# A change to a kernel

A Trainium2 kernel in Tile for eight cores. Each change is traced through the code before it is run; then its result is given, and at the end why.

## The inputs

From the reference program:

~~~python
kernel_name = 'mk_sandwich_d1_jaxref_r4_2db92d'
_drawn_inputs = setup_float32
def setup_float32(seed: int=0):
    np.random.seed(seed)
    _w = jnp.asarray
    def _L0_attn_setup():
        import jax, jax.numpy as jnp
        import numpy as np
        DIM = 256
        EPS = 1e-05
        def _layernorm(x, w, b):
            mu = jnp.mean(x, axis=-1, keepdims=True)
            var = jnp.mean(jnp.square(x - mu), axis=-1, keepdims=True)
            return (x - mu) * jax.lax.rsqrt(var + EPS) * w + b
        key = jax.random.key(0)
        ks = jax.random.split(key, 7)
        C = DIM
        x = jax.random.normal(ks[0], (4, 1024, C), dtype=jnp.float32)
        norm_w = jnp.ones((C,), dtype=jnp.float32)
        norm_b = jnp.zeros((C,), dtype=jnp.float32)
        s = 1.0 / np.sqrt(C)
        qkv_w = jax.random.uniform(ks[1], (3 * C, C), dtype=jnp.float32, minval=-s, maxval=s)
        qkv_b = jax.random.uniform(ks[2], (3 * C,), dtype=jnp.float32, minval=-s, maxval=s)
        proj_w = jax.random.uniform(ks[3], (C, C), dtype=jnp.float32, minval=-s, maxval=s)
        proj_b = jax.random.uniform(ks[4], (C,), dtype=jnp.float32, minval=-s, maxval=s)
        return {'x': x, 'norm_w': norm_w, 'norm_b': norm_b, 'qkv_w': qkv_w, 'qkv_b': qkv_b, 'proj_w': proj_w, 'proj_b': proj_b}
    _L0_attn_in = _L0_attn_setup()
    def _L0_ffn_setup():
        import jax, jax.numpy as jnp
        import numpy as np
        B, M, D = (4, 512, 256)
        N, P = (64, 32)
        key = jax.random.key(0)
        k1, k2, k3, k4 = jax.random.split(key, 4)
        x = jax.random.normal(k1, (B, M, D), dtype=jnp.float32)
        phi = jax.random.normal(k2, (D, N, P), dtype=jnp.float32) * (1.0 / np.sqrt(D))
        W = jax.random.normal(k3, (N, D, D), dtype=jnp.float32) * (1.0 / np.sqrt(D))
        b = jax.random.normal(k4, (N, D), dtype=jnp.float32) * 0.01
        return {'x': x, 'phi': phi, 'W': W, 'b': b}
    _L0_ffn_in = _L0_ffn_setup()
    _d = {'L0_attn_x': _L0_attn_in['x'], 'L0_attn_norm_w': _L0_attn_in['norm_w'], 'L0_attn_norm_b': _L0_attn_in['norm_b'], 'L0_attn_qkv_w': _L0_attn_in['qkv_w'], 'L0_attn_qkv_b': _L0_attn_in['qkv_b'], 'L0_attn_proj_w': _L0_attn_in['proj_w'], 'L0_attn_proj_b': _L0_attn_in['proj_b'], 'L0_ffn_phi': _L0_ffn_in['phi'], 'L0_ffn_W': _L0_ffn_in['W'], 'L0_ffn_b': _L0_ffn_in['b']}
    _x0 = _d['L0_attn_x']
    _d['L0_attn_x'] = jax.random.normal(jax.random.fold_in(jax.random.key(0), 1), (2, 2048, 256), dtype=_x0.dtype)
    del _x0
    return _d
def setup_float32(seed=0):
    import zlib
    import numpy as np
    out = dict(_drawn_inputs(seed))
    spreads = {'L0_attn_norm_w': (1.0, 0.2), 'L0_attn_norm_b': (0.0, 0.1)}
    factors = {'L0_attn_proj_b': 8.0, 'L0_ffn_b': 8.0}
    for name, (base, spread) in spreads.items():
        noise = np.random.default_rng([zlib.crc32(name.encode()), seed]).standard_normal(out[name].shape)
        drawn = base * np.exp(spread * noise) if base else spread * noise
        out[name] = jnp.asarray(drawn.astype(out[name].dtype))
    for name, factor in factors.items():
        out[name] = (out[name] * factor).astype(out[name].dtype)
    return out
def setup_inputs():
    return {k: jnp.asarray(v).astype(jnp.bfloat16) for k, v in setup_float32(0).items()}
~~~

## The kernel

This version passes the check below.

~~~python
from contextlib import ExitStack
from concourse import bass, mybir
from concourse.replica_groups import get_cc_xor_peer_info
GROUPS = [list(range(8))]
EPS = 1e-5
LIMIT = (24.0 / 16.0) ** 2
def input_shard_spec():
    cores = ("core_a", "core_b", "hbm")
    return {
        "L0_attn_x": (None, cores, None),
        "L0_ffn_W": (cores, None, None),
        "L0_ffn_b": (cores, None),
    }
def kernel(tc, ins, outs):
    nc = tc.nc
    bf = mybir.dt.bfloat16
    f32 = mybir.dt.float32
    A = mybir.ActivationFunctionType
    O = mybir.AluOpType
    E = mybir.EngineType
    x_d = ins["L0_attn_x"]
    out = outs[0]
    V, S_, G, P = nc.vector, nc.scalar, nc.gpsimd, nc.tensor
    with ExitStack() as es:
        cp = es.enter_context(tc.sbuf_pool(name="cp", bufs=1))
        wp = es.enter_context(tc.sbuf_pool(name="wp", bufs=2))
        psum = es.enter_context(tc.tile_pool(name="psum", bufs=1, space=bass.MemoryType.PSUM))
        turns = {"a": 0, "b": 0, "y": 0}
        def ps(tag, shape, name, dt=None):
            n = {"a": 2, "b": 3, "y": 1}[tag]
            i = turns[tag] % n
            turns[tag] += 1
            return psum.tile(shape, dt or f32, name=name, tag=f"{tag}{i}")
        def T(name, shape, dt=bf):
            return cp.tile(shape, dt, name=name)
        es.enter_context(tc.manual_schedule(engines={E.PE, E.DVE, E.Activation, E.SP, E.Pool}))
        x = T("x", [128, 4, 256])
        nc.sync.dma_start(out=x[:, 0:2, :], in_=x_d[0].rearrange("(j p) f -> p j f", p=128))
        nc.scalar.dma_start(out=x[:, 2:4, :], in_=x_d[1].rearrange("(j p) f -> p j f", p=128))
        qkv = T("qkv", [128, 6, 256])
        qkv_d = ins["L0_attn_qkv_w"].rearrange("(t p) c -> p t c", p=128)
        w_bc = T("w_bc", [128, 256])
        b_bc = T("b_bc", [128, 256])
        nc.sync.dma_start(out=b_bc[:], in_=ins["L0_attn_norm_b"][:].unsqueeze(0).to_broadcast([128, 256]))
        nc.sync.dma_start(out=qkv[:, 4:6, :], in_=qkv_d[:, 4:6, :])
        nc.sync.dma_start(out=w_bc[:], in_=ins["L0_attn_norm_w"][:].unsqueeze(0).to_broadcast([128, 256]))
        nc.sync.dma_start(out=qkv[:, 0:4, :], in_=qkv_d[:, 0:4, :])
        pw = T("pw", [128, 2, 256])
        nc.sync.dma_start(out=pw[:], in_=ins["L0_attn_proj_w"].rearrange("(t p) c -> p t c", p=128))
        qbias = T("qbias", [128, 6])
        nc.sync.dma_start(out=qbias[:], in_=ins["L0_attn_qkv_b"].rearrange("(t p) -> p t", p=128))
        pbz = T("pbz", [128, 256])
        G.memset(pbz[:], 0.0)
        nc.sync.dma_start(out=pbz[127:128, :], in_=ins["L0_attn_proj_b"][:].unsqueeze(0))
        phi = [T(f"phi{k}", [128, 2048]) for k in range(2)]
        phi_d = ins["L0_ffn_phi"].rearrange("(k p) n q -> p k (n q)", p=128)
        W = [T(f"W{k}", [128, 4, 2, 256]) for k in range(2)]
        W_d = ins["L0_ffn_W"].rearrange("n (k p) e -> p n k e", p=128)
        yb = T("yb", [128, 2, 256])
        zero = T("zero", [128, 512])
        V.memset(zero[:], 0.0)
        epst = T("epst", [128, 1], f32)
        V.memset(epst[:], EPS)
        warm = T("warm", [128, 1], f32)
        S_.activation(warm[:], epst[:], A.Sqrt)
        ident = T("ident", [128, 128])
        nident = T("nident", [128, 128])
        for tile_, val in ((ident, 1.0), (nident, -1.0)):
            G.memset(tile_[:], 0.0)
            G.affine_select(out=tile_[:], in_=tile_[:], pattern=[[-1, 128]], base=0,
                            channel_multiplier=1, compare_op=O.not_equal, fill=val)
        fin = [T(f"fin{t}", [128, 8, 256]) for t in range(4)]
        V.memset(fin[0][:, 1:8, :], 0.0)
        V.memset(fin[1][:, 1:8, :], 0.0)
        ones = T("ones", [128, 1])
        V.memset(ones[:], 1.0)
        gs = [T(f"gs{b}", [128, 8, 64]) for b in range(2)]
        gr = [T(f"gr{b}", [128, 8, 64]) for b in range(2)]
        tsb = T("tsb", [64, 256])
        tall = T("tall", [128, 4, 256])
        sls = [T(f"sls{g}", [128, 8, 256]) for g in range(4)]
        slr = [T(f"slr{g}", [128, 8, 256]) for g in range(4)]
        ysb = [T(f"ysb{q}", [128, 2, 256]) for q in range(2)]
        ey = [T(f"ey{q}", [128, 8, 2, 258]) for q in range(2)]
        for q in range(2):
            G.memset(ey[q][:, :, :, 256:258], 1.0)
        so = [g[:] for g in gr] + [tall[:]] + [s[:] for s in slr] + [e[:] for e in ey] + [f[:] for f in fin]
        cc = es.enter_context(tc.collective(replica_groups=GROUPS, shared_outs=so, sems=13))
        sems = cc.sems
        def dummy(n):
            wps = ps("y", [128, 512], "wps")
            for i in range(n):
                P.matmul(wps[:], lhsT=zero[:, 0:128], rhs=zero[:], start=i == 0, stop=i == n - 1)
        st = T("st", [128, 4, 6], f32)
        mv = T("mv", [128, 4, 2], f32)
        vv = T("vv", [128, 4], f32)
        rsq = T("rsq", [128, 4], f32)
        xm = [T(f"xm{t}", [128, 256]) for t in range(4)]
        ru = [T(f"ru{t}", [128, 256]) for t in range(4)]
        dummy(9)
        for t in range(4):
            V.bn_stats(out=st[:, t, :], in_=x[:, t, :])
        for t in range(4):
            V.bn_aggr(out=mv[:, t, :], in_=st[:, t, :])
        V.tensor_scalar(out=vv[:], in0=mv[:, :, 1], scalar1=1.0 + EPS, scalar2=EPS * EPS, op0=O.mult, op1=O.add)
        V.reciprocal(out=rsq[:], in_=vv[:])
        for t in range(4):
            S_.activation(xm[t][:, 255:256], vv[:, t:t + 1], A.Sqrt)
        def center(t):
            V.tensor_scalar(out=xm[t][:, 0:255], in0=x[:, t, 0:255], scalar1=mv[:, t, 0:1], scalar2=None, op0=O.subtract)
        center(0)
        center(1)
        S_.activation(ru[0][:], xm[0][:], A.Identity, scale=rsq[:, 0:1])
        V.tensor_scalar(out=ru[1][:], in0=xm[1][:], scalar1=rsq[:, 1:2], scalar2=None, op0=O.mult)
        center(2)
        center(3)
        S_.activation(ru[2][:], xm[2][:], A.Identity, scale=rsq[:, 2:3])
        V.tensor_scalar(out=ru[3][:], in0=xm[3][:], scalar1=rsq[:, 3:4], scalar2=None, op0=O.mult)
        gp = []
        for h in range(2):
            tt = (2 * h, 2 * h + 1)
            g_ = ps("a", [128, 2, 256], "gp")
            gp.append(g_)
            for kc in range(2):
                for j in range(2):
                    P.matmul(g_[:, kc, :], lhsT=xm[tt[j]][:, kc * 128:kc * 128 + 128], rhs=ru[tt[j]][:],
                             start=j == 0, stop=j == 1)
        def gs_evac(b):
            S_.copy(out=gs[b][:].rearrange("p s (k j) -> p k s j", k=4),
                    in_=gp[b][:].rearrange("p k (c s j) -> p (k c) s j", c=2, s=8))
            inc = cc.remote_dma_broadcast_einops(gr[b][:], gs[b][:], remote_sem=sems[b], rearrange="R p S f -> S p R f")
            cc.wait_inc(sems[b], inc, acquire=[gr[b][:]])
        junk = T("junk", [128, 6, 256])
        cb = T("cb", [128, 6], f32)
        s255 = T("s255", [128, 6], f32)
        qw = T("qw", [128, 6, 256])
        wt = T("wt", [128, 6, 256])
        for o in (4, 5, 0, 1, 2, 3):
            G.tensor_tensor(out=junk[:, o, :], in0=qkv[:, o, :], in1=b_bc[:], op=O.mult)
        def cbsum(o):
            S_.activation(junk[:, o, :], junk[:, o, :], A.Identity, accum_out=cb[:, o:o + 1])
        def fold_w(a, b):
            V.tensor_tensor(out=qw[:, a:b, :], in0=qkv[:, a:b, :], in1=w_bc[:].unsqueeze(1).to_broadcast([128, b - a, 256]), op=O.mult)
        def fold_s(a, b):
            V.tensor_copy(out=s255[:, a:b], in_=qw[:, a:b, 255])
        def fold_x(a, b):
            for o in range(a, b):
                V.tensor_scalar(out=wt[:, o, 0:255], in0=qw[:, o, 0:255], scalar1=s255[:, o:o + 1], scalar2=None, op0=O.subtract)
        def col255(a, b):
            V.tensor_tensor(out=wt[:, a:b, 255], in0=cb[:, a:b], in1=qbias[:, a:b], op=O.add)
        ve = T("ve", [128, 4], f32)
        rho = T("rho", [128, 4], f32)
        rq = T("rq", [128, 4], f32)
        evv = T("evv", [128, 4], f32)
        diag = [T(f"diag{t}", [128, 128]) for t in range(4)]
        xc = [T(f"xc{t}", [128, 256]) for t in range(4)]
        pwT = T("pwT", [128, 2, 256])
        xmT = T("xmT", [128, 2, 512])
        Am = T("Am", [128, 2, 256])
        Qm = T("Qm", [128, 2, 256])
        ptp = ps("b", [128, 2, 256], "ptp", bf)
        utp = ps("b", [128, 2, 512], "utp", bf)
        gsum = T("gsum", [128, 2, 2, 32])
        g4 = [T(f"g4{b}", [128, 4, 64]) for b in range(2)]
        def gtree(b, k):
            if k == 0:
                V.tensor_tensor(out=g4[b][:], in0=gr[b][:, 0:4, :], in1=gr[b][:, 4:8, :], op=O.add)
            elif k == 1:
                V.tensor_tensor(out=g4[b][:, 0:2, :], in0=g4[b][:, 0:2, :], in1=g4[b][:, 2:4, :], op=O.add)
            else:
                V.tensor_tensor(out=gsum[:, :, b, :], in0=g4[b][:, 0, :].rearrange("p (k j) -> p k j", k=2),
                                in1=g4[b][:, 1, :].rearrange("p (k j) -> p k j", k=2), op=O.add)
        for oc in range(2):
            for ec in range(2):
                P.transpose(ptp[:, oc, ec * 128:ec * 128 + 128], pw[:, ec, oc * 128:oc * 128 + 128], ident[:])
        for kc in range(2):
            for t in range(4):
                P.transpose(utp[:, kc, t * 128:t * 128 + 128], xm[t][:, kc * 128:kc * 128 + 128], ident[:])
        fold_w(4, 6)
        V.tensor_scalar(out=ve[:], in0=mv[:, :, 1], scalar1=EPS, scalar2=None, op0=O.add)
        fold_s(4, 6)
        V.reciprocal(out=rq[:], in_=ve[:])
        gs_evac(0)
        gs_evac(1)
        fold_x(4, 6)
        cbsum(4)
        cbsum(5)
        V.tensor_copy(out=pwT[:], in_=ptp[:])
        V.tensor_tensor(out=rq[:], in0=rq[:], in1=vv[:], op=O.mult)
        S_.activation(rho[:], rq[:], A.Sqrt)
        for t in range(4):
            G.tensor_tensor(out=diag[t][:], in0=ident[:], in1=rho[:, t:t + 1].to_broadcast([128, 128]), op=O.mult)
        fold_w(0, 4)
        col255(4, 6)
        qp = ps("b", [128, 2, 256], "qp")
        for ic in range(2):
            for oc in range(2):
                P.matmul(qp[:, ic, :], lhsT=wt[:, 4 + oc, ic * 128:ic * 128 + 128], rhs=pwT[:, oc, :],
                         start=oc == 0, stop=oc == 1)
        S_.copy(out=xmT[:, 1, :], in_=utp[:, 1, :])
        cbsum(0)
        S_.copy(out=Qm[:], in_=qp[:])
        for o in range(1, 4):
            cbsum(o)
        S_.copy(out=xmT[:, 0, :], in_=utp[:, 0, :])
        nc.sync.dma_start(out=phi[0][:], in_=phi_d[:, 0, :])
        V.tensor_copy(out=phi[1][0:1, 0:1], in_=gs[1][0:1, 0, 0:1])
        nc.sync.dma_start(out=phi[1][:], in_=phi_d[:, 1, :])
        fold_s(0, 4)
        gtree(0, 0)
        fold_x(0, 1)
        gtree(0, 1)
        fold_x(1, 2)
        gtree(0, 2)
        gtree(1, 0)
        fold_x(2, 3)
        gtree(1, 1)
        fold_x(3, 4)
        gtree(1, 2)
        dummy(3)
        ops = {}
        for j in range(2):
            op_ = ps("a", [128, 2, 512], "op")
            for b in range(2):
                t = 2 * b + j
                ops[t] = op_[:, b, 0:256]
                P.matmul(ops[t], lhsT=diag[t][:], rhs=x[:, t, :], start=True, stop=False)
                P.matmul(ops[t], lhsT=xmT[:, 1, t * 128:t * 128 + 128], rhs=pbz[:], start=False, stop=False)
        tp = ps("b", [64, 256], "tp")
        for kc in range(2):
            P.matmul(tp[:], lhsT=gsum[:, kc].rearrange("p b j -> p (b j)"), rhs=Qm[:, kc, :], start=kc == 0, stop=kc == 1)
        col255(0, 4)
        V.tensor_copy(out=tsb[:], in_=tp[:])
        inc = 0
        for i in range(4):
            inc += cc.remote_dma_broadcast_einops(tall[:, i, :], tsb[16 * i:16 * i + 16, :], remote_sem=sems[2],
                                                  repeat="R p e -> S (R p) e")
        cc.wait_inc(sems[2], inc, acquire=[tall[:]])
        ap_ = ps("b", [128, 2, 256], "ap")
        for ic in range(2):
            for oc in range(2):
                P.matmul(ap_[:, ic, :], lhsT=wt[:, oc, ic * 128:ic * 128 + 128], rhs=wt[:, 2 + oc, :],
                         start=oc == 0, stop=oc == 1)
        S_.mul(out=Am[:], in_=ap_[:], mul=1.0 / 16.0)
        V.tensor_scalar(out=evv[:], in0=vv[:], scalar1=EPS, scalar2=None, op0=O.mult)
        for t in range(4):
            V.tensor_scalar(out=xc[t][:], in0=x[:, t, :], scalar1=mv[:, t, 0:1], scalar2=None, op0=O.subtract)
        sqp = [T(f"sqp{k}", [128, 2048]) for k in range(2)]
        for h in range(4):
            c = slice(512 * h, 512 * h + 512)
            G.tensor_tensor(out=sqp[1][:, c], in0=phi[1][:, c], in1=phi[1][:, c], op=O.mult)
        for t in range(2, 4):
            G.memset(fin[t][:, 1:8, :], 0.0)
        dummy(2)
        rps = [ps("b", [128, 512], f"rp{j}") for j in range(2)]
        Rm = [T(f"Rm{j}", [128, 512]) for j in range(2)]
        for jc in range(2):
            for ic in (1, 0):
                P.matmul(rps[jc][:], lhsT=Am[:, ic, jc * 128:jc * 128 + 128], rhs=xmT[:, ic, :], start=ic == 1, stop=ic == 0)
        S_.activation(sqp[0][:, 0:1024], phi[0][:, 0:1024], A.Square)
        S_.copy(out=Rm[0][:], in_=rps[0][:])
        V.tensor_copy(out=Rm[1][:], in_=rps[1][:])
        for k in range(2):
            V.tensor_copy(out=W[k][0:1, 0, 0, 0:1], in_=tsb[0:1, 0:1])
            nc.sync.dma_start(out=W[k][:], in_=W_d[:, 4 * k:4 * k + 4])
        for i in range(4):
            nc.sync.dma_start(out=yb[32 * i:32 * i + 32, :, :],
                              in_=ins["L0_ffn_b"][i::4, :].unsqueeze(0).to_broadcast([32, 2, 256]))
        def pair(ap, j):
            return ap.rearrange("p (b j) -> p j b", j=2)[:, j]
        x1 = [T(f"x1{t}", [128, 256]) for t in range(4)]
        z = [T(f"z{t}", [128, 256]) for t in range(4)]
        ac = [T(f"ac{t}", [128, 256]) for t in range(4)]
        junk3 = T("junk3", [128, 256])
        st2 = [T(f"st2{t}", [128, 6], f32) for t in range(4)]
        mv2 = [T(f"mv2{j}", [128, 2, 2], f32) for j in range(2)]
        small = {n: [T(f"{n}{j}", [128, 2], f32) for j in range(2)]
                 for n in ("v2", "rc2", "r2", "nma", "q", "qq", "lo", "cov", "v3", "sd3", "r3", "r23")}
        v2, rc2, r2, nma, q_, qq, lo, cov, v3, sdx, r3, r23 = small.values()
        dg3 = [T(f"dg3{t}", [128, 128]) for t in range(4)]
        dg23 = [T(f"dg23{t}", [128, 128]) for t in range(4)]
        zT = T("zT", [128, 2, 512])
        zd = [T(f"zd{j}", [128, 2, 128]) for j in range(2)]
        for t in (0, 2, 1, 3):
            for kc in range(2):
                P.matmul(ops[t], lhsT=Rm[kc][:, t * 128:t * 128 + 128], rhs=tall[:, 2 * (t // 2) + kc, :], start=False, stop=kc == 1)
        def stats2(j, b):
            V.bn_stats(out=st2[2 * b + j][:], in_=ops[2 * b + j])
        def cross(j, b):
            t = 2 * b + j
            V.scalar_tensor_tensor(out=junk3[:], in0=ops[t], scalar=2.0 / 256.0, in1=xc[t][:], op0=O.mult, op1=O.mult,
                                   accum_out=cov[j][:, b:b + 1])
        def aggr2(j, b):
            V.bn_aggr(out=mv2[j][:, b, :], in_=st2[2 * b + j][:])
        def var2(j):
            V.tensor_tensor(out=v2[j][:], in0=mv2[j][:, :, 1], in1=pair(evv[:], j), op=O.add)
            V.tensor_scalar(out=nma[j][:], in0=mv2[j][:, :, 0], scalar1=-1.0, scalar2=None, op0=O.mult)
            V.reciprocal(out=rc2[j][:], in_=v2[j][:])
            S_.activation(r2[j][:], rc2[j][:], A.Sqrt)
        def q2(j):
            V.tensor_tensor(out=q_[j][:], in0=mv2[j][:, :, 1], in1=rc2[j][:], op=O.mult)
        def q3(j):
            V.tensor_tensor(out=qq[j][:], in0=q_[j][:], in1=pair(ve[:], j), op=O.add)
        def q4(j):
            V.tensor_scalar(out=lo[j][:], in0=qq[j][:], scalar1=-1.0, scalar2=EPS, op0=O.mult, op1=O.add)
        def centered(j, b):
            S_.activation(ac[2 * b + j][:], ops[2 * b + j], A.Identity, bias=nma[j][:, b:b + 1])
        def var3(j):
            for b in range(2):
                c = slice(b, b + 1)
                V.scalar_tensor_tensor(out=v3[j][:, c], in0=cov[j][:, c], scalar=r2[j][:, c], in1=lo[j][:, c], op0=O.mult, op1=O.max)
            for b in range(2):
                c = slice(b, b + 1)
                S_.activation(sdx[j][:, c], v3[j][:, c], A.Sqrt, bias=qq[j][:, c])
        def rstd3(j):
            V.reciprocal(out=r3[j][:], in_=sdx[j][:])
            for b in range(2):
                S_.activation(dg3[2 * b + j][:], (ident, nident)[b][:], A.Identity, scale=r3[j][:, b:b + 1])
            V.tensor_tensor(out=r23[j][:], in0=r2[j][:], in1=r3[j][:], op=O.mult)
            for b in range(2):
                V.tensor_scalar(out=dg23[2 * b + j][:], in0=(ident, nident)[b][:], scalar1=r23[j][:, b:b + 1], scalar2=None, op0=O.mult)
        def zdiff(j):
            zdp = ps("b", [128, 2, 128], "zdp")
            for kc in range(2):
                c = slice(kc * 128, kc * 128 + 128)
                for i, (a_, d_) in enumerate(((xc, dg3), (ac, dg23))):
                    for b in range(2):
                        P.matmul(zdp[:, kc, :], lhsT=a_[2 * b + j][:, c], rhs=d_[2 * b + j][:], start=i + b == 0, stop=i + b == 2)
            S_.copy(out=zd[j][:], in_=zdp[:])
        def x1_mm(t):
            b, j = divmod(t, 2)
            V.scalar_tensor_tensor(out=x1[t][:], in0=ac[t][:], scalar=r2[j][:, b:b + 1], in1=x[:, t, :], op0=O.mult, op1=O.add)
        def z_mm(t):
            b, j = divmod(t, 2)
            V.tensor_scalar(out=z[t][:], in0=x1[t][:], scalar1=mv[:, t, 0:1], scalar2=r3[j][:, b:b + 1], op0=O.subtract, op1=O.mult)
        stats2(0, 0)
        stats2(0, 1)
        aggr2(0, 0)
        cross(0, 0)
        aggr2(0, 1)
        var2(0)
        centered(0, 0)
        centered(0, 1)
        cross(0, 1)
        q2(0)
        stats2(1, 0)
        q3(0)
        q4(0)
        var3(0)
        stats2(1, 1)
        rstd3(0)
        dummy(8)
        zdiff(0)
        aggr2(1, 0)
        aggr2(1, 1)
        cross(1, 0)
        var2(1)
        centered(1, 0)
        centered(1, 1)
        cross(1, 1)
        q2(1)
        x1_mm(0)
        q3(1)
        q4(1)
        var3(1)
        x1_mm(2)
        rstd3(1)
        S_.activation(warm[:], epst[:], A.Exp)
        S_.activation(sqp[0][:, 1024:2048], phi[0][:, 1024:2048], A.Square)
        phv = [p_[:].rearrange("p (s g f) -> p g s f", s=8, g=4) for p_ in phi]
        S = T("S", [128, 4], f32)
        def colsum():
            sp = ps("b", [128, 4], "sp")
            for b in range(2):
                for dc in range(2):
                    for j in range(2):
                        P.matmul(sp[:, 2 * b + dc:2 * b + dc + 1], lhsT=z[2 * b + j][:, dc * 128:dc * 128 + 128], rhs=ones[:],
                                 start=j == 0, stop=j == 1)
            V.tensor_scalar(out=S[:], in0=sp[:], scalar1=0.5, scalar2=None, op0=O.mult)
        th = [[T(f"th{j}{h}", [128, 2, 512]) for h in range(2)] for j in range(2)]
        def dmm(h, j):
            dp = ps("a", [128, 2, 512], "dp")
            for i in range(2):
                for kc in range(2):
                    P.matmul(dp[:, i, :], lhsT=zd[j][:, kc, :], rhs=phv[kc][:, 2 * h + i], start=kc == 0, stop=kc == 1)
            S_.activation(th[j][h][:], dp[:], A.Tanh, scale=0.5)
        def smm(g, b, dc):
            i = 2 * b + dc
            slp = ps("b", [128, 512], "slp")
            for j in range(2):
                P.matmul(slp[:], lhsT=z[2 * b + j][:, dc * 128:dc * 128 + 128], rhs=th[j][g // 2][:, g % 2, :], start=j == 0, stop=j == 1)
            dst = sls[g][:, :, i * 64:i * 64 + 64]
            src = slp[:].rearrange("p (s f) -> p s f", s=8)
            sg = 0.5 if b == 0 else -0.5
            if dc == 0:
                V.tensor_scalar(out=dst, in0=src, scalar1=sg, scalar2=S[:, i:i + 1], op0=O.mult, op1=O.add)
            else:
                S_.activation(dst, src, A.Identity, scale=sg, bias=S[:, i:i + 1])
        def ssend(g):
            inc = cc.remote_dma_broadcast_einops(slr[g][:], sls[g][:], remote_sem=sems[3 + g], rearrange="R p S f -> S p R f")
            cc.wait_inc(sems[3 + g], inc, acquire=[slr[g][:]])
        s4 = [T(f"s4{g}", [128, 4, 256]) for g in range(4)]
        ss = [T(f"ss{g}", [128, 256]) for g in range(4)]
        def slsum(g, k):
            if k == 0:
                V.tensor_tensor(out=s4[g][:], in0=slr[g][:, 0:4, :], in1=slr[g][:, 4:8, :], op=O.add)
            elif k == 1:
                V.tensor_tensor(out=s4[g][:, 0:2, :], in0=s4[g][:, 0:2, :], in1=s4[g][:, 2:4, :], op=O.add)
            else:
                V.tensor_tensor(out=ss[g][:], in0=s4[g][:, 0, :], in1=s4[g][:, 1, :], op=O.add)
        def ymm(q):
            yp = ps("y", [128, 2, 256], "yp")
            for b in range(2):
                for dc in range(2):
                    for i in range(4):
                        g = 2 * q + i // 2
                        h = i % 2
                        c0 = (2 * b + dc) * 64 + h * 32
                        n = 2 * g + h
                        P.matmul(yp[32 * i:32 * i + 32, b, :], lhsT=ss[g][:, c0:c0 + 32], rhs=W[n // 4][:, n % 4, dc, :],
                                 start=dc == 0, stop=dc == 1, tile_position=(0, 32 * i))
            V.tensor_tensor(out=ysb[q][:], in0=yp[:], in1=yb[:, q, :].unsqueeze(1).to_broadcast([128, 2, 256]), op=O.add)
            inc = cc.remote_dma_broadcast_einops(ey[q][:, :, :, 0:256], ysb[q][:], remote_sem=sems[7 + q], repeat="R p b e -> S p R b e")
            cc.wait_inc(sems[7 + q], inc, acquire=[ey[q][:]])
        PT = [T(f"PT{k}", [128, 2, 512]) for k in range(8)]
        def lT(k):
            lp = ps("a", [128, 2, 512], "lp")
            for h in range(2):
                blk = 2 * k + h
                for kc in range(2):
                    P.matmul(lp[:, h, :], lhsT=phi[kc][:, blk * 128:blk * 128 + 128], rhs=zT[:, kc, :], start=kc == 0, stop=kc == 1)
            S_.activation(PT[k][:], lp[:], A.Exp)
        dmm(0, 0)
        dmm(1, 0)
        zdiff(1)
        for t in (1, 3):
            x1_mm(t)
        for t in range(4):
            z_mm(t)
        dmm(0, 1)
        dmm(1, 1)
        colsum()
        ztp = ps("b", [128, 2, 512], "ztp", bf)
        for t in range(4):
            for kc in range(2):
                P.transpose(ztp[:, kc, t * 128:t * 128 + 128], z[t][:, kc * 128:kc * 128 + 128], ident[:])
        V.tensor_copy(out=zT[:], in_=ztp[:])
        nrm = ps("b", [128, 16], "nrm")
        for blk in range(16):
            for k in range(2):
                P.matmul(nrm[:, blk:blk + 1], lhsT=sqp[k][:, blk * 128:blk * 128 + 128], rhs=ones[:], start=k == 0, stop=k == 1)
        nmax = T("nmax", [128, 1])
        V.tensor_reduce(out=nmax[:], in_=nrm[:], op=O.max, axis=mybir.AxisListType.X)
        order = ((0, 0), (0, 1), (1, 0), (1, 1))
        for g in range(2):
            for bd in order:
                smm(g, *bd)
            ssend(g)
            if g == 0:
                nrow = ps("y", [1, 128], "nrow")
                P.matmul(nrow[:], lhsT=nmax[:], rhs=ident[:], start=True, stop=True)
                ntop = T("ntop", [1, 1], f32)
                flag = T("flag", [1, 1], mybir.dt.int32)
                V.tensor_reduce(out=ntop[:], in_=nrow[:], op=O.max, axis=mybir.AxisListType.X)
                V.tensor_scalar(out=flag[:], in0=ntop[:], scalar1=LIMIT, scalar2=None, op0=O.is_gt)
        for t in range(2, 4):
            V.tensor_copy(out=fin[t][0:1, 0, 0:1], in_=fin[t][0:1, 1, 0:1])
        smm(2, 0, 0)
        smm(2, 0, 1)
        smm(2, 1, 0)
        slsum(0, 0)
        smm(2, 1, 1)
        ssend(2)
        smm(3, 0, 0)
        slsum(0, 1)
        smm(3, 0, 1)
        smm(3, 1, 0)
        slsum(0, 2)
        smm(3, 1, 1)
        ssend(3)
        for k in range(3):
            slsum(1, k)
        lT(0)
        lT(1)
        ymm(0)
        lT(2)
        lT(3)
        for k in range(3):
            slsum(2, k)
        for k in range(3):
            slsum(3, k)
        lT(4)
        lT(5)
        ymm(1)
        lT(6)
        lT(7)
        unsafe = nc.values_load(flag[0:1, 0:1], engines=[E.PE, E.DVE, E.Activation], min_val=0, max_val=1)
        with tc.If(unsafe > 0):
            for t in range(4):
                lt = [ps("a", [128, 2, 512], "lt") for _ in range(2)]
                mx = wp.tile([128, 2], f32, name="mx")
                nmx = wp.tile([128, 1], f32, name="nmx")
                et = wp.tile([128, 2048], bf, name="et")
                for h in range(2):
                    for i in range(2):
                        c = (2 * h + i) * 512
                        for kc in range(2):
                            P.matmul(lt[h][:, i, :], lhsT=zT[:, kc, t * 128:t * 128 + 128], rhs=phi[kc][:, c:c + 512], start=kc == 0, stop=kc == 1)
                    V.tensor_reduce(out=mx[:, h:h + 1], in_=lt[h][:].rearrange("p i f -> p (i f)"), op=O.max, axis=mybir.AxisListType.X)
                V.tensor_tensor(out=nmx[:], in0=mx[:, 0:1], in1=mx[:, 1:2], op=O.max)
                V.tensor_scalar(out=nmx[:], in0=nmx[:], scalar1=-1.0, scalar2=None, op0=O.mult)
                for h in range(2):
                    S_.activation(et[:, h * 1024:h * 1024 + 1024], lt[h][:].rearrange("p i f -> p (i f)"), A.Exp, bias=nmx[:])
                for h in range(2):
                    tr = ps("b", [128, 4, 2, 128], "tr", bf)
                    for k in range(4):
                        for q in range(2):
                            c = (8 * h + 2 * k + q) * 128
                            P.transpose(tr[:, k, q, :], et[:, c:c + 128], ident[:])
                    for k in range(4):
                        V.tensor_copy(out=PT[4 * h + k][:, :, t * 128:t * 128 + 128], in_=tr[:, k])
        S_.activation(warm[:], epst[:], A.Sqrt)
        fps = {}
        def omm(t, q):
            if q == 0:
                fps[t] = ps("b" if t < 3 else "y", [128, 257], "fp")
            for k in range(8):
                P.matmul(fps[t][:], lhsT=PT[k][:, q, t * 128:t * 128 + 128], rhs=ey[q][:, k, t // 2, 0:257],
                         start=q == 0 and k == 0, stop=q == 1 and k == 7)
        st3 = [T(f"st3{t}", [128, 6], f32) for t in range(4)]
        mv3 = [T(f"mv3{t}", [128, 2], f32) for t in range(4)]
        ss3 = [T(f"ss3{t}", [128, 1], f32) for t in range(4)]
        sd3 = [T(f"sd3{t}", [128, 1], f32) for t in range(4)]
        r4 = [T(f"r4{t}", [128, 1], f32) for t in range(4)]
        fc = [T(f"fc{t}", [128, 256]) for t in range(4)]
        def norm(t):
            fp = fps[t]
            S_.activation(ss3[t][:], fp[:, 256:257], A.Square, scale=EPS ** 0.5)
            V.bn_stats(out=st3[t][:], in_=fp[:, 0:256])
            V.bn_aggr(out=mv3[t][:], in_=st3[t][:])
            S_.activation(sd3[t][:], mv3[t][:, 1:2], A.Sqrt, bias=ss3[t][:])
            V.tensor_scalar(out=fc[t][:], in0=fp[:, 0:256], scalar1=mv3[t][:, 0:1], scalar2=None, op0=O.subtract)
            V.reciprocal(out=r4[t][:], in_=sd3[t][:])
        def deliver(t):
            b, j = divmod(t, 2)
            V.scalar_tensor_tensor(out=fin[t][:, 0, :], in0=fc[t][:], scalar=r4[t][:], in1=x1[t][:], op0=O.mult, op1=O.add)
            masks = {}
            for arm in tc.SwitchCoreId([E.Pool], n=128):
                r = arm.logical % 8
                if r:
                    to = get_cc_xor_peer_info(arm.logical, r, node_id_4=arm.node_id_4)
                    cc.remote_dma(fin[t][:, r, :], fin[t][:, 0, :], remote_sem=sems[9 + t], pid=to.peer_pid,
                                  routing_id=to.peer_routing_id, dma_engine_mask=to.peer_dma_mask)
                else:
                    total = 0
                    for k in range(1, 8):
                        frm = get_cc_xor_peer_info(arm.logical + k, k, node_id_4=arm.node_id_4)
                        total += frm.peer_dma_mask.bit_count()
                    cc.wait_inc(sems[9 + t], total, acquire=[fin[t][:, 1:8, :]])
            nc.sync.dma_start(out=out[b].rearrange("(r j p) e -> j p r e", r=8, j=2)[j], in_=fin[t][:])
        for t, q in ((0, 0), (1, 0), (0, 1), (1, 1), (2, 0), (2, 1), (3, 0), (3, 1)):
            omm(t, q)
        for t in range(4):
            norm(t)
            deliver(t)
~~~

## The check

Each version is built for the chip and then run in the instruction-level simulator with its race detector on. The run must end, and the outputs must be finite and agree with the reference within bounds. A version can fail by a data race, a semaphore race, a deadlock, NaN or inf, wrong values, a read of memory that it has not written, or a refusal by the build. The simulator fills memory that was never written with NaN and refuses most reads of bytes that still belong to an earlier tile. Tile gives a tile its slot at its first write; tiles of one tag take their slots in the order in which the code first writes them, while other ready work may be reordered; a deadlock over slots is found when the kernel is built.

## Change 1, to the kernel above

~~~diff
--- before.py
+++ after.py
@@ -197,12 +197,13 @@
             for oc in range(2):
                 P.matmul(qp[:, ic, :], lhsT=wt[:, 4 + oc, ic * 128:ic * 128 + 128], rhs=pwT[:, oc, :],
                          start=oc == 0, stop=oc == 1)
-        S_.copy(out=xmT[:, 1, :], in_=utp[:, 1, :])
         cbsum(0)
+        cbsum(1)
         S_.copy(out=Qm[:], in_=qp[:])
-        for o in range(1, 4):
-            cbsum(o)
-        S_.copy(out=xmT[:, 0, :], in_=utp[:, 0, :])
+        cbsum(2)
+        cbsum(3)
+        for kc in (1, 0):
+            S_.copy(out=xmT[:, kc, :], in_=utp[:, kc, :])
         nc.sync.dma_start(out=phi[0][:], in_=phi_d[:, 0, :])
         V.tensor_copy(out=phi[1][0:1, 0:1], in_=gs[1][0:1, 0, 0:1])
         nc.sync.dma_start(out=phi[1][:], in_=phi_d[:, 1, :])
@@ -217,16 +218,8 @@
         gtree(1, 1)
         fold_x(3, 4)
         gtree(1, 2)
-        dummy(3)
-        ops = {}
-        for j in range(2):
-            op_ = ps("a", [128, 2, 512], "op")
-            for b in range(2):
-                t = 2 * b + j
-                ops[t] = op_[:, b, 0:256]
-                P.matmul(ops[t], lhsT=diag[t][:], rhs=x[:, t, :], start=True, stop=False)
-                P.matmul(ops[t], lhsT=xmT[:, 1, t * 128:t * 128 + 128], rhs=pbz[:], start=False, stop=False)
-        tp = ps("b", [64, 256], "tp")
+        dummy(5)
+        tp = ps("y", [64, 256], "tp")
         for kc in range(2):
             P.matmul(tp[:], lhsT=gsum[:, kc].rearrange("p b j -> p (b j)"), rhs=Qm[:, kc, :], start=kc == 0, stop=kc == 1)
         col255(0, 4)
@@ -242,6 +235,14 @@
                 P.matmul(ap_[:, ic, :], lhsT=wt[:, oc, ic * 128:ic * 128 + 128], rhs=wt[:, 2 + oc, :],
                          start=oc == 0, stop=oc == 1)
         S_.mul(out=Am[:], in_=ap_[:], mul=1.0 / 16.0)
+        ops = {}
+        for j in range(2):
+            op_ = ps("a", [128, 2, 512], "op")
+            for b in range(2):
+                t = 2 * b + j
+                ops[t] = op_[:, b, 0:256]
+                P.matmul(ops[t], lhsT=diag[t][:], rhs=x[:, t, :], start=True, stop=False)
+                P.matmul(ops[t], lhsT=xmT[:, 1, t * 128:t * 128 + 128], rhs=pbz[:], start=False, stop=False)
         V.tensor_scalar(out=evv[:], in0=vv[:], scalar1=EPS, scalar2=None, op0=O.mult)
         for t in range(4):
             V.tensor_scalar(out=xc[t][:], in0=x[:, t, :], scalar1=mv[:, t, 0:1], scalar2=None, op0=O.subtract)
@@ -251,15 +252,15 @@
             G.tensor_tensor(out=sqp[1][:, c], in0=phi[1][:, c], in1=phi[1][:, c], op=O.mult)
         for t in range(2, 4):
             G.memset(fin[t][:, 1:8, :], 0.0)
-        dummy(2)
         rps = [ps("b", [128, 512], f"rp{j}") for j in range(2)]
         Rm = [T(f"Rm{j}", [128, 512]) for j in range(2)]
         for jc in range(2):
             for ic in (1, 0):
                 P.matmul(rps[jc][:], lhsT=Am[:, ic, jc * 128:jc * 128 + 128], rhs=xmT[:, ic, :], start=ic == 1, stop=ic == 0)
         S_.activation(sqp[0][:, 0:1024], phi[0][:, 0:1024], A.Square)
-        S_.copy(out=Rm[0][:], in_=rps[0][:])
-        V.tensor_copy(out=Rm[1][:], in_=rps[1][:])
+        V.tensor_copy(out=Rm[0][:], in_=rps[0][:])
+        S_.copy(out=Rm[1][:], in_=rps[1][:])
+        S_.activation(sqp[0][:, 1024:2048], phi[0][:, 1024:2048], A.Square)
         for k in range(2):
             V.tensor_copy(out=W[k][0:1, 0, 0, 0:1], in_=tsb[0:1, 0:1])
             nc.sync.dma_start(out=W[k][:], in_=W_d[:, 4 * k:4 * k + 4])
@@ -268,6 +269,7 @@
                               in_=ins["L0_ffn_b"][i::4, :].unsqueeze(0).to_broadcast([32, 2, 256]))
         def pair(ap, j):
             return ap.rearrange("p (b j) -> p j b", j=2)[:, j]
+        x1c = [T(f"x1c{t}", [128, 256]) for t in range(4)]
         x1 = [T(f"x1{t}", [128, 256]) for t in range(4)]
         z = [T(f"z{t}", [128, 256]) for t in range(4)]
         ac = [T(f"ac{t}", [128, 256]) for t in range(4)]
@@ -275,10 +277,9 @@
         st2 = [T(f"st2{t}", [128, 6], f32) for t in range(4)]
         mv2 = [T(f"mv2{j}", [128, 2, 2], f32) for j in range(2)]
         small = {n: [T(f"{n}{j}", [128, 2], f32) for j in range(2)]
-                 for n in ("v2", "rc2", "r2", "nma", "q", "qq", "lo", "cov", "v3", "sd3", "r3", "r23")}
-        v2, rc2, r2, nma, q_, qq, lo, cov, v3, sdx, r3, r23 = small.values()
+                 for n in ("v2", "rc2", "r2", "nma", "q", "qq", "lo", "cov", "v3", "sd3", "r3")}
+        v2, rc2, r2, nma, q_, qq, lo, cov, v3, sdx, r3 = small.values()
         dg3 = [T(f"dg3{t}", [128, 128]) for t in range(4)]
-        dg23 = [T(f"dg23{t}", [128, 128]) for t in range(4)]
         zT = T("zT", [128, 2, 512])
         zd = [T(f"zd{j}", [128, 2, 128]) for j in range(2)]
         for t in (0, 2, 1, 3):
@@ -312,61 +313,58 @@
             for b in range(2):
                 c = slice(b, b + 1)
                 S_.activation(sdx[j][:, c], v3[j][:, c], A.Sqrt, bias=qq[j][:, c])
+        def x1_mm(t):
+            b, j = divmod(t, 2)
+            V.scalar_tensor_tensor(out=x1c[t][:], in0=ac[t][:], scalar=r2[j][:, b:b + 1], in1=xc[t][:], op0=O.mult, op1=O.add)
         def rstd3(j):
             V.reciprocal(out=r3[j][:], in_=sdx[j][:])
-            for b in range(2):
-                S_.activation(dg3[2 * b + j][:], (ident, nident)[b][:], A.Identity, scale=r3[j][:, b:b + 1])
-            V.tensor_tensor(out=r23[j][:], in0=r2[j][:], in1=r3[j][:], op=O.mult)
-            for b in range(2):
-                V.tensor_scalar(out=dg23[2 * b + j][:], in0=(ident, nident)[b][:], scalar1=r23[j][:, b:b + 1], scalar2=None, op0=O.mult)
+            S_.activation(dg3[j][:], ident[:], A.Identity, scale=r3[j][:, 0:1])
+            V.tensor_scalar(out=dg3[2 + j][:], in0=nident[:], scalar1=r3[j][:, 1:2], scalar2=None, op0=O.mult)
         def zdiff(j):
             zdp = ps("b", [128, 2, 128], "zdp")
             for kc in range(2):
-                c = slice(kc * 128, kc * 128 + 128)
-                for i, (a_, d_) in enumerate(((xc, dg3), (ac, dg23))):
-                    for b in range(2):
-                        P.matmul(zdp[:, kc, :], lhsT=a_[2 * b + j][:, c], rhs=d_[2 * b + j][:], start=i + b == 0, stop=i + b == 2)
+                for b in (1, 0):
+                    P.matmul(zdp[:, kc, :], lhsT=x1c[2 * b + j][:, kc * 128:kc * 128 + 128], rhs=dg3[2 * b + j][:], start=b == 1, stop=b == 0)
             S_.copy(out=zd[j][:], in_=zdp[:])
-        def x1_mm(t):
-            b, j = divmod(t, 2)
-            V.scalar_tensor_tensor(out=x1[t][:], in0=ac[t][:], scalar=r2[j][:, b:b + 1], in1=x[:, t, :], op0=O.mult, op1=O.add)
         def z_mm(t):
             b, j = divmod(t, 2)
-            V.tensor_scalar(out=z[t][:], in0=x1[t][:], scalar1=mv[:, t, 0:1], scalar2=r3[j][:, b:b + 1], op0=O.subtract, op1=O.mult)
+            V.tensor_scalar(out=z[t][:], in0=x1c[t][:], scalar1=r3[j][:, b:b + 1], scalar2=None, op0=O.mult)
         stats2(0, 0)
         stats2(0, 1)
         aggr2(0, 0)
         cross(0, 0)
         aggr2(0, 1)
+        cross(0, 1)
         var2(0)
         centered(0, 0)
         centered(0, 1)
-        cross(0, 1)
         q2(0)
-        stats2(1, 0)
         q3(0)
         q4(0)
         var3(0)
+        x1_mm(0)
+        x1_mm(2)
+        rstd3(0)
+        dummy(13)
+        zdiff(0)
+        dummy(2)
+        stats2(1, 0)
         stats2(1, 1)
-        rstd3(0)
-        dummy(8)
-        zdiff(0)
         aggr2(1, 0)
+        cross(1, 0)
         aggr2(1, 1)
-        cross(1, 0)
+        cross(1, 1)
         var2(1)
         centered(1, 0)
         centered(1, 1)
-        cross(1, 1)
         q2(1)
-        x1_mm(0)
         q3(1)
         q4(1)
         var3(1)
-        x1_mm(2)
+        x1_mm(1)
+        x1_mm(3)
         rstd3(1)
         S_.activation(warm[:], epst[:], A.Exp)
-        S_.activation(sqp[0][:, 1024:2048], phi[0][:, 1024:2048], A.Square)
         phv = [p_[:].rearrange("p (s g f) -> p g s f", s=8, g=4) for p_ in phi]
         S = T("S", [128, 4], f32)
         def colsum():
@@ -433,9 +431,7 @@
         dmm(0, 0)
         dmm(1, 0)
         zdiff(1)
-        for t in (1, 3):
-            x1_mm(t)
-        for t in range(4):
+        for t in (0, 2, 1, 3):
             z_mm(t)
         dmm(0, 1)
         dmm(1, 1)
@@ -520,6 +516,8 @@
                     for k in range(4):
                         V.tensor_copy(out=PT[4 * h + k][:, :, t * 128:t * 128 + 128], in_=tr[:, k])
         S_.activation(warm[:], epst[:], A.Sqrt)
+        for t in range(4):
+            V.tensor_scalar(out=x1[t][:], in0=x1c[t][:], scalar1=mv[:, t, 0:1], scalar2=None, op0=O.add)
         fps = {}
         def omm(t, q):
             if q == 0:
~~~

### Trace

1. Hunks in order.
 - ACT queue: `cbsum(1)` moves ahead of the `Qm` copy, and both `xmT` copies move after `cbsum(3)`. Touches `junk`, `cb`, `utp`, `Qm`.
 - `dummy(3)` becomes `dummy(5)`, the `op` block leaves, and `tp` goes from tag "b" to tag "y".
 - The `op` block returns after the `Am` multiply (tags a0, a1).
 - `dummy(2)` goes. The `Rm` evacuations swap engines. The second half of `sqp[0]` moves up.
 - `x1c` is added; `r23` and `dg23` are removed.
 - `x1_mm` now writes `x1c`; `rstd3`, `zdiff` and `z_mm` are rewritten.
 - The j=0 and j=1 call sequence is reordered, with `dummy(13)` and a new `dummy(2)`.
 - The late `x1_mm` calls go, and the `z_mm` order becomes 0, 2, 1, 3.
 - `x1` is formed on Vector after the `If`.

2. PSUM size. Tags a0 and a1 hold [128,2,512] f32, two banks each; b0 to b2 and y0 take one each: 4+3+1 = 8 banks. `tp` [64,256] f32 is 1 KiB per partition and fits the y0 bank, which `wps` already sizes. No growth.

3. Turns of tag "b" by hand. New list: `ptp` 0, `utp` 1, `qp` 2, `ap` 3→b0, `rp0` 4→b1, `rp1` 5→b2, `zdp` 6→b0, `zdp` 7→b1, `sp` 8→b2, `ztp` 9→b0, `nrm` 10→b1, sixteen `slp` 11 to 26, eight `tr` 27 to 34, `fp` 35, 36, 37→b2, b0, b1. Does any tile get its first write before the last reader of the slot's former holder is written?
 - `ap` in b0 follows the `pwT` copy of `ptp`.
 - `rp0` in b1 follows both `xmT` copies of `utp`.
 - `rp1` in b2 follows the `Qm` copy.
 - `zdp` 6 follows `S_.mul(out=Am...)`; `zdp` 7 follows the `Rm[0]` copy.
 - `sp` follows the `Rm[1]` copy, `ztp` the first `zd` copy, and `nrm` the second `zd` copy.
 - The three live `fp` tiles have three different slots.
 Every former reader comes earlier in the code, so each wait points backwards.

4. Tag "y" has one slot: `wps`(9), `wps`(5), `tp`, `wps`(13), `wps`(2), `nrow`, `yp`, `yp`, and `fp` for t=3. Could `dummy(13)` overwrite `tp` while it is read? Its first write needs the release of `tp`, after `V.tensor_copy(out=tsb[:], in_=tp[:])`. That copy waits for `col255(0, 4)` ahead of it on Vector, hence for `cbsum(3)` on ACT; no instruction in that chain needs `dummy(13)`. The `start=i == 0` of `wps` clears bits only in y0, where no group is open. This closes.

5. Tag "a": `gp`, `gp`, `op` j=0→a0, `op` j=1→a1, `dp`→a0, `dp`→a1. The `gp` readers are the `gs_evac` copies, earlier. `dmm(0, 0)` takes a0 after `cross(0,1)` and `centered(0,1)`. `dmm(1, 0)` takes a1 after `cross(1,1)` and `centered(1,1)`. All are written before the two calls, so the late `stats2(1, *)` does no harm.

6. Are the `op` accumulation groups intact? `op_[:, b, 0:256]` begins at 2 KiB multiples, so each of the four groups owns a bank. `start=True` is the diag matmul, then pbz, then two `Rm` matmuls with `start=False`. Between them PE writes b1 and b2 only (`rps`). The Trainium skill's PSUM page states that `first_mm` clears only its own bank's bits, so the partial sums survive. The operands `diag`, `x`, `xmT[:, 1]`, `pbz` are all written earlier.

7. ACT against Vector and PE, looking for a cycle. ACT: `cbsum(4..5)`, `rho`, `cbsum(0)`, `cbsum(1)`, `Qm` (needs `qp`, needs `wt` 4 and 5 from Vector's earlier `col255(4, 6)`), `cbsum(2..3)`, `xmT` copies, `Am`. Vector reaches `col255(0, 4)`, which needs `cbsum(0..3)`; none of those waits for anything later on Vector. PE does `tp`, `ap_`, `op`, `rps`. `ap_` needs `wt` 0 to 3, `op` needs `xmT`, and `rps` needs `Am`. The dependences are acyclic.

8. `Rm` swap. Vector copies `rps[0]` into `Rm[0]` and ACT copies `rps[1]`: different banks, fp32 PSUM read, bf16 SBUF write, one PSUM input each. The moved `Square` reads `phi[0]`, loaded by an earlier DMA, and writes `sqp[0][:, 1024:2048]`, read only by `nrm` much later. This closes.

9. The algebra. `xc` is x minus its mean and `ac` is the attention output minus its mean, so `x1c = ac*r2 + xc` is x1 minus mean(x). The normalized part has zero mean, which the former `z = (x1 - mean) * r3` already used. So `z = x1c*r3` agrees. The former `zdiff` summed `xc*r3` and `ac*r2*r3` with signs; now it is `x1c*r3`, the same sum with one bf16 rounding of `x1c`, of relative size about 2^-9. No bias enters.

10. `zdiff` details. `dg3[j]` comes from `ident` and `r3[:, 0:1]` (t=j, b=0); `dg3[2 + j]` from `nident` and `r3[:, 1:2]` (b=1). In the loop `b in (1, 0)`, `start=b == 1` and `stop=b == 0` match the order. The kc=0 and kc=1 groups share a bank, but kc=0 has closed before kc=1's start clears bits. No add is lost.

11. Who writes before each read? `x1_mm(0)` and `x1_mm(2)` run before `rstd3(0)` and `zdiff(0)`; `x1_mm(1)` and `x1_mm(3)` before `rstd3(1)` and `zdiff(1)`. `z_mm` 0, 2, 1, 3 follows all four. Each reads `ac` from a `centered` already written, and `r2` from `var2`. `colsum`, `ztp` and `smm` follow `z`. Does `cross(0,1)` before `var2(0)` lack anything? It needs `ops[2]` and `xc[2]`, both written, and `junk3` rewrites stay on Vector. `cov` is not read until `var3`.

12. `x1` is now written only after the `If`: `V.tensor_scalar(out=x1[t][:], in0=x1c[t][:], scalar1=mv[:, t, 0:1], ...)`. Its only remaining reader is `deliver`, which follows. The scalar is a [128,1] fp32 pointer, and both SBUF inputs start at partition 0. Rounding twice to bf16 costs well under a percent. No leftover use of `r23` or `dg23` remains, and `small.values()` unpacks eleven names from eleven keys.

13. Space: `x1c` adds 2048 B per partition; `dg23` and `r23` return about 1 KiB. A rough total of all tiles is near 194,200 B against about 208 KiB usable, so it fits.

14. Collectives: no send, wait count or semaphore changes. `fin[2]` and `fin[3]` memsets remain ordered before this core's `ysb` sends by the unchanged Vector copies, and peers need those sends before they deliver. The removed and added `dummy` calls carry no wait for others.

15. Weighing. No fault was found on any schedule. The riskiest new access is `tp` in the single y slot, followed by `dummy(13)`; it is closed by the earlier `V.tensor_copy(out=tsb[:], in_=tp[:])` that releases it. The next risk is the extra rounding of `x1c`, which is small. The forecast is a pass.

Verdict before the run: it passes the check (chance of passing: 92 in 100).

### Result

The version passed the check.

## Why change 1 passed

A near version read memory that it had not written, or went out of bounds:

~~~text
concourse.bass_interp.WorkerFailure: Worker process crashed during simulation: 1 (exit code 1), 2 (exit code 1), 3 (exit code 1), 4 (exit code 1), 5 (exit code 1), 6 (exit code 1), 7 (exit code 1), 8 (exit code 1)
Worker 1 raised RuntimeError: Attempt to read data for sbuf tensor sqp0_358 (id: 82) accessed memory that's uninitialized
(The other workers' errors are in this exception's `raised`, and on stderr.)
~~~

From that version to this one:

~~~diff
--- before.py
+++ after.py
@@ -261,4 +261,5 @@
         V.tensor_copy(out=Rm[0][:], in_=rps[0][:])
         S_.copy(out=Rm[1][:], in_=rps[1][:])
+        S_.activation(sqp[0][:, 1024:2048], phi[0][:, 1024:2048], A.Square)
         for k in range(2):
             V.tensor_copy(out=W[k][0:1, 0, 0, 0:1], in_=tsb[0:1, 0:1])
~~~

The place that could most easily have broken is the second half of `sqp[0]`. The change deletes its old writer, the `Square` after the `A.Exp` warm-up, and adds `S_.activation(sqp[0][:, 1024:2048], phi[0][:, 1024:2048], A.Square)` after the `Rm[1]` copy. The first `Square` covers only `0:1024`, so the moved line is the sole writer of columns 1024 to 2047.

The only reader is the `nrm` loop, whose `lhsT=sqp[k][:, blk * 128:blk * 128 + 128]` reaches column 1024 at `blk` 8. The `Square` comes earlier in the code and its source is filled by `nc.sync.dma_start(out=phi[0][:], ...)`, so Tile orders the pair.

The near version differs by exactly this line, and its run stopped with "sbuf tensor sqp0_358 ... accessed memory that's uninitialized". The message does not name the reader, but the `nrm` loop is the only one in the code, and its matmul at `k` 0, `blk` 8 is the first to reach the unwritten columns. The deciding rule, that most reads of never-written bytes are refused, this matmul's among them, comes from the check and the message. Bytes left undefined feed `nmax` and then `flag`, so a chip could choose the branch on stale data (not run).

The other moves hold too: `x1c` is written by `x1_mm` before `zdiff` and `z_mm`, and `x1` is written before `deliver`.

The trace in hindsight. Step 8 decided the case: it names the moved `Square`, its source and its only reader, `nrm`. Step 6 has one false statement, "Between them PE writes b1 and b2 only (rps)". Between the pbz matmul of `ops[0]` and its `Rm` matmuls, PE also writes the `op` banks of t=2, 1 and 3. These are separate banks, as the same step says, so the group survives. Step 1 overstates one move: only the `xmT[:, 1]` copy moves after `cbsum(3)`, because the `xmT[:, 0]` copy already stood there; nothing later rests on it. The counts recheck: 8 banks, `fp` turns 35 to 37 in b2, b0, b1, and eleven names in `small`. The result settles in the simulator the doubts about `tp` in the single "y" slot and about the added rounding of `x1c`. No step rested on left-out lines.

To carry over. When a change moves the instruction that fills one part of a tile, check that the new writer is present, covers the same columns and precedes every reader of that part.
